# A change to a kernel

A Trainium2 kernel in raw Bass. Each change is traced through the code before it is run; then its result is given, and at the end why.

## The inputs

The reference program's inputs, by name, type and shape:

~~~text
x: float32 [12500, 64]
src: int32 [200000]
dst: int32 [200000]
edge_attr_2: float32 [200000, 2]
edge_type_8: int32 [200000]
L0_gnn_W1: float32 [9, 64, 64]
L0_gnn_root1: float32 [64, 64]
L0_gnn_b1: float32 [64]
L0_gnn_W2: float32 [9, 64, 64]
L0_gnn_root2: float32 [64, 64]
L0_gnn_b2: float32 [64]
L1_gnn_W1: float32 [8, 64, 64]
L1_gnn_root1: float32 [64, 64]
L1_gnn_b1: float32 [64]
L1_gnn_W2: float32 [8, 64, 64]
L1_gnn_root2: float32 [64, 64]
L1_gnn_b2: float32 [64]
~~~

## The kernel

This version passes the check below. Lines that stand in the diff are not repeated here, as marked.

~~~python
from contextlib import ExitStack
import concourse.bass as bass
from concourse import mybir
FP32 = mybir.dt.float32
INT32 = mybir.dt.int32
ALU = mybir.AluOpType
ACT = mybir.ActivationFunctionType
AX = mybir.AxisListType
NODES, EDGES, D = 12500, 200000, 64
P = 128
WINDOW = 128
ROWS = -(-NODES // P)
NODES_UP = ROWS * P
GROUP = 14
# ... lines 15 to 21 stand in the diff
LAYER_K = [SPLINE_K, SPLINE_K, RELATIONS, RELATIONS]
LAYERS = len(LAYER_K)
LAST_N = 1 << 17
MAX_PASSES = -(-(NODES + 1) // WINDOW)
PARTS = [(0, 24), (24, 48), (48, 72), (72, ROWS)]
LONGEST = max(b - a for a, b in PARTS)
BATCH = 8
BATCHES = -(-ROWS // BATCH)
EPS = 1e-5
MUL, ADD, SUB, MAX = ALU.mult, ALU.add, ALU.subtract, ALU.max
BANK = 512
SPLITS = {SPLINE_K: 2, RELATIONS: 1}
assert GROUPS % 2 == 0 and GROUP % CHUNK == 0
def gnn_kernel(nc, x, src, dst, attr, etype, weights, roots, biases, out):
    ctx = ExitStack()
    with ctx:
        def sb(name, shape, dt=FP32):
            return ctx.enter_context(nc.sbuf_tensor(name, shape, dt))
# ... lines 40 to 46 stand in the diff
        rel = sb("rel", [P, TILES])
        srcs = sb("srcs", [P, TILES + 2 * GROUP], INT32)
        relation = sb("relation", [P, TILES])
        rows = sb("rows", [P, 2, GROUP, D])
        index = sb("index", [P, 2, GROUP], INT32)
        coef = sb("coef", [P, GROUP, SPLINE_K])
        relq = sb("relq", [P, GROUP])
        S = sb("S", [P, GROUP, WINDOW])
        M = sb("M", [P, GROUP, SPLINE_K * D])
        A_sb = sb("A_sb", [P, SPLINE_K * D])
        AT_sb = sb("AT_sb", [P, 5, P])
        acc_in = sb("acc_in", [P, D])
        acc_sum = sb("acc_sum", [P, D])
        acc_init = sb("acc_init", [P, ROWS, D])
        flat = M[:, :, :].rearrange("p t n -> p (t n)")
        attr_sb = flat[:, 0:2 * TILES].rearrange("p (a t) -> p a t", a=2)
        etype_sb = flat[:, 2 * TILES:3 * TILES].bitcast(INT32)
        squares = [flat[:, 3 * TILES + i * LONGEST * D:3 * TILES + (i + 1) * LONGEST * D] for i in range(2)]
        dst_sb = acc_init[:, :, :].rearrange("p r f -> p (r f)")[:, 0:TILES].bitcast(INT32)
        hT_sb = sb("hT_sb", [P, 2, 4 * P])
        W_sb = [sb(f"W{l}", [P, 5, D]) for l in range(LAYERS)]
        root_sb = [sb(f"root{l}", [P, 2 * D]) for l in range(LAYERS)]
        bias_sb = [sb(f"bias{l}", [P, D]) for l in range(LAYERS)]
        ident = sb("ident", [P, P])
        node_i = sb("node_i", [P, WINDOW], INT32)
        node = sb("node", [P, WINDOW])
        eps = sb("eps", [P, 1])
        zeros = sb("zeros", [P, D])
        least = sb("least", [P, 2, GROUPS])
        ends = sb("ends", [GROUPS, 2])
        ends_wide = sb("ends_wide", [GROUPS, 2, P])
        ends_i = sb("ends_i", [1, 2, GROUPS], INT32)
        span = sb("span", [1, GROUPS])
        tab = sb("tab", [1, GROUPS, 2], INT32)
        mean = sb("mean", [P, ROWS])
        var = sb("var", [P, ROWS])
        std = sb("std", [P, ROWS])
        A = ctx.enter_context(nc.psum_tensor("A", [P, 2, 1024], FP32))
        AT = ctx.enter_context(nc.psum_tensor("AT", [P, 2, 512], FP32))
        O = ctx.enter_context(nc.psum_tensor("O", [P, 2, 512], FP32))
        s_x = [sem(f"s_x{i}") for i in range(len(PARTS))]
        s_acc_back = [sem(f"s_acc_back{i}") for i in range(len(PARTS))]
        s_edges = [sem(f"s_edges_{n}") for n in ("src", "dst", "attr", "type")]
        s_weights = sem("s_weights")
        s_root_zero = sem("s_root_zero")
        s_const = sem("s_const")
# ... lines 93 to 99 stand in the diff
        s_std = sem("s_std")
        s_h = sem("s_h")
        s_table = sem("s_table")
        s_finished = sem("s_finished")
        s_hT = sem("s_hT")
# ... lines 105 to 110 stand in the diff
        s_tab_ends = sem("s_tab_ends")
        s_tab_wide = sem("s_tab_wide")
        s_tab = sem("s_tab")
        s_index = sem("s_index")
        s_gathered = [[sem(f"s_gathered{a}_{c}") for c in range(CHUNKS)] for a in range(2)]
        s_rel = sem("s_rel")
        s_coef = sem("s_coef")
        s_vec_chunk = sem("s_vec_chunk")
        s_chunk_free = sem("s_chunk_free")
        s_A_sb = sem("s_A_sb")
        s_AT = sem("s_AT")
        s_AT_sb = sem("s_AT_sb")
        s_O = sem("s_O")
# ... lines 124 to 133 stand in the diff
            return reg
        @block.sync
        def _(eng):
            eng.dma_start(dst_sb, dst).then_inc(s_edges[1], 16)
            for i, (a, b) in enumerate(PARTS):
                eng.dma_start(xres[:, a:b, :], node_view(x, a, b)).then_inc(s_x[i], 16)
                if i == 0:
                    eng.dma_start(attr_sb, attr).then_inc(s_edges[2], 16)
            eng.dma_start(etype_sb, etype).then_inc(s_edges[3], 16)
            eng.dma_start(srcs[:, 0:TILES], src).then_inc(s_edges[0], 16)
            eng.dma_start(srcs[:, TILES:], src[:, 0:2 * GROUP]).then_inc(s_edges[0], 16)
            eng.dma_start(acc_in[:, :], x[0:P, :]).then_inc(s_acc_load, 16)
            passes = counter(eng, "sync_passes")
            first_row = counter(eng, "sync_first_row")
            stores = counter(eng, "sync_stores")
            sums = counter(eng, "sync_sums")
            for l in range(LAYERS):
                if l in table:
                    for i, (a, b) in enumerate(PARTS):
                        eng.wait_ge(s_h, len(PARTS) * (l // 2) + i + 1)
                        eng.dma_start(node_view(table[l], a, b), h[:, a:b, :]).then_inc(s_table, 16)
                eng.wait_ge(s_init, BATCHES * (l + 1))
                eng.dma_start(node_view(acc[l], 0, ROWS), acc_init[:, :, :]).then_inc(s_acc_init, 16)
                eng.dma_start(acc[l][NODES_UP:ACC_ROWS, :], zeros[:, :]).then_inc(s_acc_store, 16)
                eng.wait_ge(s_acc_init, 16 * (l + 1))
                if l == 0:
                    eng.wait_ge(s_tab, 1)
                with eng.Fori(0, GROUPS) as g:
                    start = eng.value_load(tab[0:1, bass.ds(g, 1), 0:1].rearrange("p a b -> p (a b)"),
                                           min_val=0, max_val=NODES)
                    count = eng.value_load(tab[0:1, bass.ds(g, 1), 1:2].rearrange("p a b -> p (a b)"),
                                           min_val=1, max_val=MAX_PASSES)
                    eng.reg_mov(first_row, start)
                    with eng.Fori(0, count):
                        n = eng.snap(passes, min_val=0, max_val=LAST_N)
                        window = acc[l][bass.ds(eng.snap(first_row, min_val=0, max_val=NODES), WINDOW), :]
                        eng.reg_mov(stores, n * 16 + 16 * (l + 1))
                        eng.reg_mov(sums, n + (l + 2))
                        eng.wait_ge(s_acc_store, stores)
                        eng.wait_ge(s_sum, sums)
                        eng.dma_start(acc_in[:, :], window).then_inc(s_acc_load, 16)
                        eng.wait_ge(s_sum, n + (l + 3))
                        eng.dma_start(window, acc_sum[:, :]).then_inc(s_acc_store, 16)
                        eng.reg_add(passes, passes, 1)
                        eng.reg_add(first_row, first_row, WINDOW)
# ... lines 179 to 193 stand in the diff
            eng.wait_ge(s_pool, 1)
# ... lines 195 to 232 stand in the diff
            for l in range(LAYERS):
                full, rest = divmod(LAYER_K[l] * D, P)
                eng.dma_start(root_sb[l][0:D, 0:D], roots[l]).then_inc(s_weights, 16)
                eng.dma_start(root_sb[l][D:P, D:2 * D], roots[l]).then_inc(s_weights, 16)
                eng.dma_start(bias_sb[l][:, :], biases[l].rearrange("(a f) -> a f", a=1).to_broadcast([P, D]))\
                   .then_inc(s_weights, 16)
                eng.dma_start(W_sb[l][:, 0:full, :],
                              weights[l][0:full * P, :].rearrange("(c p) f -> p c f", p=P)).then_inc(s_weights, 16)
                if rest:
                    eng.dma_start(W_sb[l][0:rest, full, :], weights[l][full * P:, :]).then_inc(s_weights, 16)
            def norm(done):
                for i, (a, b) in enumerate(PARTS):
                    count = len(PARTS) * done + i
                    eng.wait_ge(s_centred, count + 1)
                    if count >= 2:
                        eng.wait_ge(s_var, count - 1)
                    eng.activation(squares[i % 2][:, 0:(b - a) * D], h[:, a:b, :].rearrange("p r f -> p (r f)"),
                                   ACT.Square).then_inc(s_squares, 1)
                    if i:
                        deviation(done, i - 1)
                deviation(done, len(PARTS) - 1)
            def deviation(done, i):
                a, b = PARTS[i]
                eng.wait_ge(s_var, len(PARTS) * done + i + 1)
                eng.activation(std[:, a:b], var[:, a:b], ACT.Sqrt, bias=eps[:, 0:1], scale=1.0 / D)                   .then_inc(s_std, 1)
            def evacuate_A(l, n):
                eng.wait_ge(s_chunk_free, n * CHUNKS + CHUNKS)
                eng.wait_ge(s_AT, n + (l + 1))
                banks, width = SPLITS[LAYER_K[l]], LAYER_K[l] * D
                eng.activation(A_sb[:, 0:width].rearrange("p (b n) -> p b n", b=banks),
                               A[:, bass.ds((n + 1) % 2, 1), 0:banks * BANK]
                               .rearrange("p a (b n) -> p (a b) n", b=banks)[:, :, 0:width // banks],
                               ACT.Copy).then_inc(s_A_sb, 1)
            def evacuate_AT(l, n):
                full, rest = divmod(LAYER_K[l] * D, P)
                eng.wait_ge(s_AT, n + (l + 2))
                eng.wait_ge(s_O, n + (l + 1))
                last = eng.activation(AT_sb[:, 0:full, :].rearrange("p c n -> p (c n)"),
                                      AT[:, 0, 0:full * P], ACT.Copy)
                if rest:
                    last = eng.activation(AT_sb[0:rest, full, :], AT[0:rest, 1, 0:P], ACT.Copy)
                last.then_inc(s_AT_sb, 1)
# ... lines 275 to 284 stand in the diff
                        eng.wait_ge(s_root, l * BATCHES + b - 1)
                    w = min(BATCH, ROWS - b * BATCH) * D
                    eng.activation(hT_sb[:, b % 2, 0:w], AT[:, b % 2, 0:w], ACT.Relu).then_inc(s_hT_sb, 1)
                if l == 0:
                    eng.wait_ge(s_tab, 1)
                with eng.Fori(0, GROUPS) as g:
                    count = eng.value_load(tab[0:1, bass.ds(g, 1), 1:2].rearrange("p a b -> p (a b)"),
                                           min_val=1, max_val=MAX_PASSES)
                    with eng.Fori(0, count):
                        n = eng.snap(passes, min_val=0, max_val=LAST_N)
                        evacuate_A(l, n)
                        evacuate_AT(l, n)
                        eng.reg_add(passes, passes, 1)
                n = eng.snap(passes, min_val=0, max_val=LAST_N)
                evacuate_A(l, n)
                evacuate_AT(l, n)
        @block.tensor
        def _(eng):
            eng.wait_ge(s_const, 2)
            eng.wait_ge(s_node, 1)
            def transpose_batch(l, b):
                part = next(i for i, (lo, hi) in enumerate(PARTS) if b * BATCH < hi)
                if l in table:
                    eng.wait_ge(s_h, len(PARTS) * (l // 2) + part + 1)
                else:
                    eng.wait_ge(s_acc_back[part], 16 * l)
                if b >= 2:
                    eng.wait_ge(s_hT_sb, l * BATCHES + b - 1)
                n = min(BATCH, ROWS - b * BATCH) // 2
                for t in range(n):
                    r = b * BATCH + 2 * t
                    last = eng.transpose(AT[:, b % 2, t * P:(t + 1) * P],
                                         h[:, r:r + 2, :].rearrange("p r f -> p (r f)"), ident[:, :])
                last.then_inc(s_hT, 1)
            def root_batch(l, b):
                eng.wait_ge(s_hT_sb, l * BATCHES + b + 1)
                if b >= 2:
                    eng.wait_ge(s_init, l * BATCHES + b - 1)
                n = min(BATCH, ROWS - b * BATCH) // 2
                for t in range(n):
                    last = eng.matmul(O[:, b % 2, t * 2 * D:(t + 1) * 2 * D], hT_sb[:, b % 2, t * P:(t + 1) * P],
                                      root_sb[l][:, :], start=True, stop=True)
                last.then_inc(s_root, 1)
            def group_tables():
                eng.wait_ge(s_tab_min, 1)
                for i in range(2):
                    last = eng.transpose(AT[0:GROUPS, 0, i * P:(i + 1) * P], least[:, i, :], ident[:, :])
                last.then_inc(s_tab_T, 1)
                eng.wait_ge(s_tab_ends, 1)
                for i in range(2):
                    last = eng.matmul(O[:, 0, i * P:i * P + GROUPS], ends_wide[:, i, :], ident[0:GROUPS, 0:GROUPS],
                                      start=True, stop=True)
                last.then_inc(s_tab_wide, 1)
            def transpose_A(l, n):
                full, rest = divmod(LAYER_K[l] * D, P)
                eng.wait_ge(s_A_sb, n + (l + 2))
                eng.wait_ge(s_AT_sb, n + (l + 1))
                for c in range(full):
                    last = eng.transpose(AT[:, 0, c * P:(c + 1) * P], A_sb[:, c * P:(c + 1) * P], ident[:, :])
                if rest:
                    last = eng.transpose(AT[0:rest, 1, 0:P], A_sb[:, full * P:full * P + rest], ident[:, :])
                last.then_inc(s_AT, 1)
            def project(l, n):
                full, rest = divmod(LAYER_K[l] * D, P)
                eng.wait_ge(s_AT_sb, n + (l + 2))
                eng.wait_ge(s_sum, n + (l + 1))
                for c in range(full):
                    last = eng.matmul(O[:, 0, 0:D], AT_sb[:, c, :], W_sb[l][:, c, :],
                                      start=(c == 0), stop=(c == full - 1 and not rest))
                if rest:
                    last = eng.matmul(O[:, 0, 0:D], AT_sb[0:rest, full, :], W_sb[l][0:rest, full, :],
                                      start=False, stop=True)
                last.then_inc(s_O, 1)
            passes = counter(eng, "tensor_passes")
            for l in range(LAYERS):
                if l == 0:
                    group_tables()
                    eng.wait_ge(s_tab, 1)
                    eng.wait_ge(s_weights, 16 * sum(4 + (k * D % P > 0) for k in LAYER_K))
                    eng.sem_inc(s_chunk_free, CHUNKS)
                    eng.sem_inc(s_AT, 1)
                    eng.sem_inc(s_O, 1)
                transpose_batch(l, 0)
                for b in range(BATCHES):
                    if b + 1 < BATCHES:
# ... lines 370 to 396 stand in the diff
        @block.vector
        def _(eng):
            steps = [0]
            def step(ins):
                steps[0] += 1
                ins.then_inc(s_v, 1)
            def settled():
                eng.wait_ge(s_v, steps[0])
            for l in range(LAYERS):
                step(eng.memset(root_sb[l][:, :], 0.0))
            settled()
            eng.memset(eps[:, :], EPS).then_inc(s_root_zero, 1)
            eng.memset(zeros[:, :], 0.0)
            eng.memset(A[:, :, :], 0.0).then_inc(s_node, 1)
            eng.wait_ge(s_const, 2)
# ... lines 412 to 419 stand in the diff
                        eng.wait_ge(s_x[i], 16)
                    else:
                        eng.wait_ge(s_acc_back[i], 16 * 2)
                        step(eng.scalar_tensor_tensor(out=xres[:, a:b, :], in0=h[:, a:b, :], scalar=0.0,
                                                      in1=xres[:, a:b, :], op0=MAX, op1=ADD))
# ... lines 425 to 434 stand in the diff
                        scaled(done, i - 2)
                variance(done, len(PARTS) - 1)
                scaled(done, len(PARTS) - 2)
                scaled(done, len(PARTS) - 1)
            def variance(done, i):
                a, b = PARTS[i]
                eng.wait_ge(s_squares, len(PARTS) * done + i + 1)
                eng.tensor_reduce(var[:, a:b], squares[i % 2][:, 0:(b - a) * D].rearrange("p (r f) -> p r f", f=D),
                                  AX.X, ADD).then_inc(s_var, 1)
            def scaled(done, i):
                a, b = PARTS[i]
                eng.wait_ge(s_std, len(PARTS) * done + i + 1)
                step(eng.reciprocal(std[:, a:b], std[:, a:b]))
                settled()
                eng.scalar_tensor_tensor(out=h[:, a:b, :], in0=h[:, a:b, :], scalar=0.0,
                                         in1=wide(std[:, a:b], D), op0=MAX, op1=MUL).then_inc(s_h, 1)
            def group_tables():
                eng.wait_ge(s_edges[1], 16)
                step(eng.tensor_copy(rel[:, :], dst_sb))
                settled()
                by_group = rel[:, :].rearrange("p (g t) -> p g t", t=GROUP)
                step(eng.tensor_reduce(least[:, 0, :], by_group, AX.X, ALU.min))
                eng.tensor_reduce(least[:, 1, :], by_group, AX.X, MAX).then_inc(s_tab_min, 1)
                eng.wait_ge(s_tab_T, 1)
                step(eng.tensor_reduce(ends[:, 0:1], AT[0:GROUPS, 0, 0:P], AX.X, ALU.min))
                step(eng.tensor_reduce(ends[:, 1:2], AT[0:GROUPS, 0, P:2 * P], AX.X, MAX))
                settled()
                eng.tensor_copy(ends_wide[:, :, :], ends[:, :].unsqueeze(2).to_broadcast([GROUPS, 2, P]))\
                   .then_inc(s_tab_ends, 1)
                eng.wait_ge(s_tab_wide, 1)
                step(eng.tensor_tensor(by_group, by_group,
                                       O[:, 0, 0:GROUPS].unsqueeze(2).to_broadcast([P, GROUPS, GROUP]), SUB))
                step(eng.tensor_copy(ends_i[0:1, :, :],
                                     O[0:1, 0, 0:2 * P].rearrange("p (a g) -> p a g", a=2)[:, :, 0:GROUPS]))
                settled()
                step(eng.tensor_tensor(ends_i[0:1, 1, :], ends_i[0:1, 1, :], ends_i[0:1, 0, :], SUB))
                step(eng.tensor_copy(tab[0:1, :, 0], ends_i[0:1, 0, :]))
                settled()
                step(eng.tensor_scalar(ends_i[0:1, 1, :], ends_i[0:1, 1, :], WINDOW.bit_length() - 1, None,
                                       ALU.arith_shift_right))
                settled()
                step(eng.tensor_scalar(span[0:1, :], ends_i[0:1, 1, :], 1.0, None, ADD))
                settled()
                eng.tensor_copy(tab[0:1, :, 1], span[0:1, :]).then_inc(s_tab, 1)
            def group_coef(l, tile0):
                if LAYER_K[l] == SPLINE_K:
                    return eng.tensor_tensor(
                        coef[:, :, :].rearrange("p t (i j) -> p t i j", j=3),
                        basis[:, 0, bass.ds(tile0, GROUP), :].unsqueeze(3).to_broadcast([P, GROUP, 3, 3]),
                        basis[:, 1, bass.ds(tile0, GROUP), :].unsqueeze(2).to_broadcast([P, GROUP, 3, 3]), MUL)
                return eng.tensor_tensor(
                    coef[:, :, 0:RELATIONS],
                    relation[:, bass.ds(tile0, GROUP)].unsqueeze(2).to_broadcast([P, GROUP, RELATIONS]),
                    node[:, 0:RELATIONS].unsqueeze(1).to_broadcast([P, GROUP, RELATIONS]), ALU.is_equal)
            def flush(l, n):
                eng.wait_ge(s_O, n + (l + 2))
                eng.wait_ge(s_acc_load, n * 16 + 16)
                eng.tensor_tensor(acc_sum[:, :], O[:, 0, 0:D], acc_in[:, :], ADD).then_inc(s_sum, 1)
            passes = counter(eng, "vector_passes")
            for l in range(LAYERS):
                if l == 0:
                    group_tables()
                    norm(0)
                    eng.wait_ge(s_edges[0], 32)
                    for side in range(2):
                        eng.tensor_copy(index[:, side, :], srcs[:, side * GROUP:(side + 1) * GROUP])\
                           .then_inc(s_index, 1)
                    eng.wait_ge(s_weights, 16 * sum(4 + (k * D % P > 0) for k in LAYER_K))
                if l == 2:
                    norm(1)
                if l:
                    eng.wait_ge(s_acc_init, 16 * l)
                for b in range(BATCHES):
                    eng.wait_ge(s_root, l * BATCHES + b + 1)
                    r0, r1 = b * BATCH, min(ROWS, (b + 1) * BATCH)
# ... lines 510 to 561 stand in the diff
    import concourse.bacc as bacc
    from concourse.bass_utils import run_bass_kernel_spmd
    def by_tile(a, fill):
# ... lines 565 to 572 stand in the diff
        "x": x,
        "src": by_tile(inputs["src"], 0),
        "dst": by_tile(inputs["dst"], NODES),
        "attr": np.ascontiguousarray(np.moveaxis(by_tile(inputs["edge_attr_2"], 0), 2, 1)),
        "etype": by_tile(inputs["edge_type_8"], 0),
    }
    for part in ("L0", "L1"):
        for n in ("1", "2"):
            w = np.asarray(inputs[f"{part}_gnn_W{n}"])
            arrays[f"W_{part}_{n}"] = np.ascontiguousarray(w.reshape(-1, D))
            arrays[f"root_{part}_{n}"] = np.ascontiguousarray(inputs[f"{part}_gnn_root{n}"])
            arrays[f"b_{part}_{n}"] = np.ascontiguousarray(inputs[f"{part}_gnn_b{n}"])
# ... lines 585 to 591 stand in the diff
               [aps["b_" + s] for s in layers], out)
    got = run_bass_kernel_spmd(nc, [arrays], core_ids=[0])
    return got.results[0]["out"][:NODES]
~~~

## The check

Each version is built for the chip and then run in the instruction-level simulator with its race detector on. The run must end, and the outputs must be finite and agree with the reference within bounds. A version can fail by a data race, a semaphore race, a deadlock, NaN or inf, wrong values, a read of memory that it has not written, or a refusal by the build. The simulator fills memory that was never written with NaN and refuses most reads of bytes that still belong to an earlier tile. The race detector takes semaphore waits and drains, with what follows from them, as order. Queue order serves between TensorE's matmuls and transposes, except in the row-tile case below; on another engine it does not order a compute instruction's write after an earlier compute instruction's read, whatever the distance. It also counts as data races, when nothing orders them, two engines on one PSUM bank and 32-partition quadrant, reads included; two matmuls from different row tiles of one tiling mode into one bank and quadrant; and two Pool instructions in which different Q7 cores both read or both write the same 16 partitions, the cores being counted from each operand's start partition. A wait on an engine's compute instruction covers its earlier compute instructions. Most reads of SBUF or PSUM bytes last written under another tensor's name are refused, padding included.

## Change 1, to the kernel above

~~~diff
--- before.py
+++ after.py
@@ -15,7 +15,8 @@
 CHUNK = 2
 CHUNKS = GROUP // CHUNK
 GROUPS = -(-EDGES // (P * GROUP))
-PAIRS = GROUPS // 2
+PAIRS = GROUPS // 2 - 1
+TAIL = -(-EDGES // P) - (GROUPS - 1) * GROUP
 TILES = GROUPS * GROUP
 ACC_ROWS = NODES_UP + WINDOW
 SPLINE_K, RELATIONS = 9, 8
@@ -40,7 +41,8 @@
         def sem(name):
             return ctx.enter_context(nc.semaphore(name))
         table = {l: nc.dram_tensor(f"table{l}", (NODES_UP, D), FP32, kind="Internal").ap() for l in (0, 2)}
-        acc = [nc.dram_tensor(f"acc{l}", (ACC_ROWS, D), FP32, kind="Internal").ap() for l in range(LAYERS)]
+        acc = [nc.dram_tensor(f"acc{l}", (ACC_ROWS, D), FP32, kind="Internal").ap() for l in range(LAYERS - 1)]
+        acc.append(out)
         xres = sb("xres", [P, ROWS, D])
         h = sb("h", [P, ROWS, D])
         basis = sb("basis", [P, 2, TILES, 3])
@@ -93,7 +95,10 @@
         s_pool = sem("s_pool")
         s_node = sem("s_node")
         s_v = sem("s_v")
+        s_basis_square = sem("s_basis_square")
+        s_basis_linear = sem("s_basis_linear")
         s_basis = sem("s_basis")
+        s_mean = sem("s_mean")
         s_centred = sem("s_centred")
         s_squares = sem("s_squares")
         s_var = sem("s_var")
@@ -105,6 +110,7 @@
         s_hT_sb = sem("s_hT_sb")
         s_root = sem("s_root")
         s_init = sem("s_init")
+        s_init_bias = sem("s_init_bias")
         s_acc_init = sem("s_acc_init")
         s_tab_min = sem("s_tab_min")
         s_tab_T = sem("s_tab_T")
@@ -124,10 +130,20 @@
         s_sum = sem("s_sum")
         s_acc_load = sem("s_acc_load")
         s_acc_store = sem("s_acc_store")
-        s_out = sem("s_out")
         block = ctx.enter_context(nc.Block())
         def node_view(dram, a, b):
             return dram[0:NODES_UP, :].rearrange("(p r) f -> p r f", r=ROWS)[:, a:b, :]
+        def wide(v, n):
+            return v.unsqueeze(2).to_broadcast([P, v.shape[1], n])
+        def tiles_of(c, last):
+            return range(c * CHUNK, min((c + 1) * CHUNK, TAIL if last else GROUP))
+        def chunks_of(last):
+            return -(-TAIL // CHUNK) if last else CHUNKS
+        def chunk_steps(c, last):
+            return CHUNKS - c if c == chunks_of(last) - 1 else 1
+        def gathered(l, side, c, pair, last=False):
+            per_layer = PAIRS * CHUNK + len(tiles_of(c, side == 1))
+            return pair * (16 * CHUNK) + 16 * (l * per_layer + len(tiles_of(c, last)))
         def counter(eng, name):
             reg = eng.alloc_register(name)
             eng.reg_mov(reg, 0)
@@ -179,15 +195,13 @@
                 n = eng.snap(passes, min_val=0, max_val=LAST_N)
                 eng.reg_mov(stores, n * 16 + 16 * (l + 1))
                 eng.wait_ge(s_acc_store, stores)
+                if l == LAYERS - 1:
+                    break
                 eng.sem_inc(s_finished, 1)
                 eng.wait_ge(s_table, 16 * len(PARTS) * (l // 2 + 1))
                 eng.wait_ge(s_root, BATCHES * (l + 1))
                 for i, (a, b) in enumerate(PARTS):
                     eng.dma_start(h[:, a:b, :], node_view(acc[l], a, b)).then_inc(s_acc_back[i], 16)
-            for i, (a, b) in enumerate(PARTS):
-                eng.wait_ge(s_h, 2 * len(PARTS) + i + 1)
-                eng.dma_start(node_view(out, a, b), h[:, a:b, :]).then_inc(s_out, 16)
-            eng.wait_ge(s_out, 16 * len(PARTS))
         @block.gpsimd
         def _(eng):
             eng.memset(ident[:, :], 0.0).then_inc(s_pool, 1)
@@ -195,38 +209,37 @@
             eng.affine_select(out=ident[:, :], in_=ident[:, :], compare_op=ALU.not_equal, fill=1.0,
                               base=0, pattern=[[-1, P]], channel_multiplier=1).then_inc(s_const, 1)
             eng.iota(node_i[:, :], pattern=[[1, WINDOW]], base=0, channel_multiplier=0).then_inc(s_const, 1)
-            b0, b1, b2 = (basis[:, :, :, i] for i in range(3))
-            eng.wait_ge(s_edges[2], 16)
-            eng.tensor_scalar(b0, attr_sb, 0.5, None, MUL).then_inc(s_pool, 1)
-            eng.tensor_tensor(b1, attr_sb, attr_sb, MUL).then_inc(s_pool, 1)
-            eng.wait_ge(s_pool, 3)
-            eng.tensor_tensor(b2, b0, attr_sb, MUL).then_inc(s_pool, 1)
-            eng.tensor_tensor(b1, attr_sb, b1, SUB).then_inc(s_pool, 1)
-            eng.wait_ge(s_pool, 5)
-            eng.tensor_tensor(b0, b2, attr_sb, SUB).then_inc(s_pool, 1)
-            eng.tensor_scalar(b1, b1, 0.5, None, ADD).then_inc(s_basis, 1)
-            eng.wait_ge(s_pool, 6)
-            eng.tensor_scalar(b0, b0, 0.5, None, ADD).then_inc(s_basis, 1)
-            eng.wait_ge(s_edges[3], 16)
-            eng.tensor_copy(relation[:, :], etype_sb).then_inc(s_basis, 1)
+            eng.wait_ge(s_basis_square, 2)
+            eng.tensor_tensor(basis[:, :, :, 1], attr_sb, basis[:, :, :, 1], SUB).then_inc(s_basis_linear, 1)
+            eng.tensor_tensor(basis[:, :, :, 0], basis[:, :, :, 2], attr_sb, SUB).then_inc(s_basis_linear, 1)
             groups = counter(eng, "gpsimd_groups")
             for l in range(LAYERS):
+                if l == 2:
+                    for i, (a, b) in enumerate(PARTS):
+                        eng.wait_ge(s_mean, i + 1)
+                        eng.tensor_tensor(h[:, a:b, :], xres[:, a:b, :], wide(mean[:, a:b], D), SUB)\
+                           .then_inc(s_centred, 1)
                 if l in table:
                     source = table[l]
                     eng.wait_ge(s_table, 16 * len(PARTS) * (l // 2 + 1))
                 else:
                     source = acc[l - 1]
                     eng.wait_ge(s_finished, l)
-                with eng.Fori(0, PAIRS):
-                    for side in range(2):
-                        group = eng.snap(groups, min_val=0, max_val=LAYERS * GROUPS)
-                        eng.wait_ge(s_index, group + 1)
-                        eng.reg_add(groups, groups, 1)
-                        for t in range(GROUP):
+                def gather(side, last=False):
+                    group = eng.snap(groups, min_val=0, max_val=LAYERS * GROUPS)
+                    eng.wait_ge(s_index, group + 1)
+                    eng.reg_add(groups, groups, 1)
+                    for c in range(chunks_of(last)):
+                        for t in tiles_of(c, last):
                             eng.indirect_dma_start(
                                 rows[:, side, t, :], None, source,
                                 bass.IndirectOffsetOnAxis(ap=index[:, side, t:t + 1], axis=0),
-                            ).then_inc(s_gathered[side][t // CHUNK], 16)
+                            ).then_inc(s_gathered[side][c], 16)
+                with eng.Fori(0, PAIRS):
+                    gather(0)
+                    gather(1)
+                gather(0)
+                gather(1, last=True)
         @block.scalar
         def _(eng):
             eng.wait_ge(s_root_zero, 1)
@@ -275,10 +288,19 @@
             eng.wait_ge(s_node, 1)
             eng.sem_inc(s_A_sb, 1)
             eng.sem_inc(s_AT_sb, 1)
+            eng.wait_ge(s_edges[2], 16)
+            eng.activation(basis[:, :, :, 1], attr_sb, ACT.Square).then_inc(s_basis_square, 1)
+            eng.wait_ge(s_basis_square, 1)
+            eng.activation(basis[:, :, :, 2], basis[:, :, :, 1], ACT.Copy, scale=0.5).then_inc(s_basis_square, 1)
             passes = counter(eng, "scalar_passes")
             for l in range(LAYERS):
                 if l in table:
                     norm(l // 2)
+                if l == 0:
+                    eng.wait_ge(s_basis_linear, 2)
+                    eng.activation(basis[:, :, :, 0:2], basis[:, :, :, 0:2], ACT.Copy, bias=0.5).then_inc(s_basis, 1)
+                    eng.wait_ge(s_edges[3], 16)
+                    eng.activation(relation[:, :], etype_sb, ACT.Copy).then_inc(s_basis, 1)
                 for b in range(BATCHES):
                     eng.wait_ge(s_hT, l * BATCHES + b + 1)
                     if b >= 2:
@@ -370,27 +392,30 @@
                         transpose_batch(l, b + 1)
                     root_batch(l, b)
                 banks, width = SPLITS[LAYER_K[l]], LAYER_K[l] * D // SPLITS[LAYER_K[l]]
-                with eng.Fori(0, GROUPS) as g:
+                def group(g, last=False):
                     count = eng.value_load(tab[0:1, bass.ds(g, 1), 1:2].rearrange("p a b -> p (a b)"),
                                            min_val=1, max_val=MAX_PASSES)
                     with eng.Fori(0, count):
                         n = eng.snap(passes, min_val=0, max_val=LAST_N)
                         buf = eng.snap(n % 2, min_val=0, max_val=1)
                         eng.wait_ge(s_A_sb, n + (l + 1))
-                        for c in range(CHUNKS):
-                            eng.wait_ge(s_vec_chunk, n * CHUNKS + (c + 1))
-                            for t in range(c * CHUNK, (c + 1) * CHUNK):
+                        for c in range(chunks_of(last)):
+                            eng.wait_ge(s_vec_chunk, n * CHUNKS + (c + chunk_steps(c, last)))
+                            for t in tiles_of(c, last):
                                 for i in range(banks):
-                                    last = eng.matmul(A[:, bass.ds(buf, 1), i * BANK:i * BANK + width]
+                                    done = eng.matmul(A[:, bass.ds(buf, 1), i * BANK:i * BANK + width]
                                                       .rearrange("p a n -> p (a n)"),
                                                       S[:, t, :], M[:, t, i * width:(i + 1) * width],
-                                                      start=(t == 0), stop=(t == GROUP - 1))
-                            last.then_inc(s_chunk_free, 1)
+                                                      start=(t == 0), stop=(t == (TAIL if last else GROUP) - 1))
+                            done.then_inc(s_chunk_free, chunk_steps(c, last))
                             if c == 1:
                                 transpose_A(l, n)
                             if c == 3:
                                 project(l, n)
                         eng.reg_add(passes, passes, 1)
+                with eng.Fori(0, GROUPS - 1) as g:
+                    group(g)
+                group(GROUPS - 1, last=True)
                 n = eng.snap(passes, min_val=0, max_val=LAST_N)
                 transpose_A(l, n)
                 project(l, n)
@@ -412,8 +437,6 @@
             step(eng.tensor_copy(node[:, :], node_i[:, :]))
             eng.sem_inc(s_sum, 1)
             eng.sem_inc(s_rel, 1)
-            def wide(v, n):
-                return v.unsqueeze(2).to_broadcast([P, v.shape[1], n])
             def norm(done):
                 for i, (a, b) in enumerate(PARTS):
                     if not done:
@@ -425,10 +448,13 @@
                     settled()
                     step(eng.tensor_reduce(mean[:, a:b], xres[:, a:b, :], AX.X, ADD))
                     settled()
-                    step(eng.tensor_scalar(mean[:, a:b], mean[:, a:b], 1.0 / D, None, MUL))
-                    settled()
-                    eng.tensor_tensor(h[:, a:b, :], xres[:, a:b, :], wide(mean[:, a:b], D), SUB)\
-                       .then_inc(s_centred, 1)
+                    if done:
+                        eng.tensor_scalar(mean[:, a:b], mean[:, a:b], 1.0 / D, None, MUL).then_inc(s_mean, 1)
+                    else:
+                        step(eng.tensor_scalar(mean[:, a:b], mean[:, a:b], 1.0 / D, None, MUL))
+                        settled()
+                        eng.tensor_tensor(h[:, a:b, :], xres[:, a:b, :], wide(mean[:, a:b], D), SUB)\
+                           .then_inc(s_centred, 1)
                     if i:
                         variance(done, i - 1)
                     if i > 1:
@@ -510,52 +536,57 @@
                     eng.tensor_tensor(acc_init[:, r0:r1, :],
                                       O[:, b % 2, 0:(r1 - r0) * D].rearrange("p (r f) -> p r f", f=D),
                                       bias_sb[l][:, :].unsqueeze(1).to_broadcast([P, r1 - r0, D]), ADD)\
-                       .then_inc(s_init, 1)
+                       .then_inc(s_init_bias if l == LAYERS - 1 else s_init, 1)
+                    if l == LAYERS - 1:
+                        eng.wait_ge(s_init_bias, b + 1)
+                        eng.tensor_tensor(acc_init[:, r0:r1, :], acc_init[:, r0:r1, :], xres[:, r0:r1, :], ADD)\
+                           .then_inc(s_init, 1)
                 if l == 0:
                     eng.wait_ge(s_basis, 3)
                 ks = LAYER_K[l]
+                def group(g, side, pair, last=False):
+                    count = eng.value_load(tab[0:1, bass.ds(g, 1), 1:2].rearrange("p a b -> p (a b)"),
+                                           min_val=1, max_val=MAX_PASSES)
+                    tile0 = g * GROUP if isinstance(g, int) else eng.snap(g * GROUP, min_val=0, max_val=TILES - GROUP)
+                    n = eng.snap(passes, min_val=0, max_val=LAST_N)
+                    eng.wait_ge(s_rel, n + g + (l * GROUPS + 1))
+                    eng.tensor_copy(relq[:, :], rel[:, bass.ds(tile0, GROUP)]).then_inc(s_rel, 1)
+                    group_coef(l, tile0).then_inc(s_coef, 1)
+                    with eng.Fori(0, count):
+                        n = eng.snap(passes, min_val=0, max_val=LAST_N)
+                        eng.wait_ge(s_rel, n + g + (l * GROUPS + 2))
+                        eng.wait_ge(s_coef, g + (l * GROUPS + 1))
+                        for c in range(chunks_of(last)):
+                            tiles = tiles_of(c, last)
+                            t0, t1 = tiles[0], tiles[-1] + 1
+                            eng.wait_ge(s_chunk_free, n * CHUNKS + (c + 1))
+                            eng.tensor_tensor(S[:, t0:t1, :],
+                                              node[:, :].unsqueeze(1).to_broadcast([P, t1 - t0, WINDOW]),
+                                              relq[:, t0:t1].unsqueeze(2).to_broadcast([P, t1 - t0, WINDOW]),
+                                              ALU.is_equal)
+                            eng.wait_ge(s_gathered[side][c], gathered(l, side, c, pair, last))
+                            for t in tiles:
+                                done = eng.scalar_tensor_tensor(
+                                    out=M[:, t, 0:ks * D].rearrange("p (k f) -> p k f", f=D),
+                                    in0=rows[:, side, t:t + 1, :].to_broadcast([P, ks, D]), scalar=0.0,
+                                    in1=coef[:, t, 0:ks].unsqueeze(2).to_broadcast([P, ks, D]),
+                                    op0=MAX, op1=MUL)
+                            done.then_inc(s_vec_chunk, chunk_steps(c, last))
+                        flush(l, n)
+                        eng.wait_ge(s_vec_chunk, n * CHUNKS + CHUNKS)
+                        eng.tensor_scalar(relq[:, :], relq[:, :], float(WINDOW), None, SUB).then_inc(s_rel, 1)
+                        eng.reg_add(passes, passes, 1)
+                    n = eng.snap(passes, min_val=0, max_val=LAST_N)
+                    eng.wait_ge(s_vec_chunk, n * CHUNKS)
+                    eng.tensor_copy(index[:, side, :], srcs[:, bass.ds(tile0 + 2 * GROUP, GROUP)])\
+                       .then_inc(s_index, 1)
                 with eng.Fori(0, PAIRS) as pair:
                     for side in range(2):
-                        g = eng.snap(pair * 2 + side, min_val=0, max_val=GROUPS - 1)
-                        count = eng.value_load(tab[0:1, bass.ds(g, 1), 1:2].rearrange("p a b -> p (a b)"),
-                                               min_val=1, max_val=MAX_PASSES)
-                        tile0 = eng.snap(g * GROUP, min_val=0, max_val=TILES - GROUP)
-                        n = eng.snap(passes, min_val=0, max_val=LAST_N)
-                        eng.wait_ge(s_rel, n + g + (l * GROUPS + 1))
-                        eng.tensor_copy(relq[:, :], rel[:, bass.ds(tile0, GROUP)]).then_inc(s_rel, 1)
-                        group_coef(l, tile0).then_inc(s_coef, 1)
-                        with eng.Fori(0, count):
-                            n = eng.snap(passes, min_val=0, max_val=LAST_N)
-                            eng.wait_ge(s_rel, n + g + (l * GROUPS + 2))
-                            eng.wait_ge(s_coef, g + (l * GROUPS + 1))
-                            for c in range(CHUNKS):
-                                t0, t1 = c * CHUNK, (c + 1) * CHUNK
-                                eng.wait_ge(s_chunk_free, n * CHUNKS + (c + 1))
-                                eng.tensor_tensor(S[:, t0:t1, :],
-                                                  node[:, :].unsqueeze(1).to_broadcast([P, CHUNK, WINDOW]),
-                                                  relq[:, t0:t1].unsqueeze(2).to_broadcast([P, CHUNK, WINDOW]),
-                                                  ALU.is_equal)
-                                eng.wait_ge(s_gathered[side][c], pair * (16 * CHUNK) + 16 * CHUNK * (l * PAIRS + 1))
-                                for t in range(t0, t1):
-                                    last = eng.scalar_tensor_tensor(
-                                        out=M[:, t, 0:ks * D].rearrange("p (k f) -> p k f", f=D),
-                                        in0=rows[:, side, t:t + 1, :].to_broadcast([P, ks, D]), scalar=0.0,
-                                        in1=coef[:, t, 0:ks].unsqueeze(2).to_broadcast([P, ks, D]),
-                                        op0=MAX, op1=MUL)
-                                last.then_inc(s_vec_chunk, 1)
-                            flush(l, n)
-                            eng.wait_ge(s_vec_chunk, n * CHUNKS + CHUNKS)
-                            eng.tensor_scalar(relq[:, :], relq[:, :], float(WINDOW), None, SUB).then_inc(s_rel, 1)
-                            eng.reg_add(passes, passes, 1)
-                        n = eng.snap(passes, min_val=0, max_val=LAST_N)
-                        eng.wait_ge(s_vec_chunk, n * CHUNKS)
-                        eng.tensor_copy(index[:, side, :], srcs[:, bass.ds(tile0 + 2 * GROUP, GROUP)])\
-                           .then_inc(s_index, 1)
+                        group(eng.snap(pair * 2 + side, min_val=0, max_val=GROUPS - 3), side, pair)
+                group(GROUPS - 2, 0, PAIRS)
+                group(GROUPS - 1, 1, PAIRS, last=True)
                 n = eng.snap(passes, min_val=0, max_val=LAST_N)
                 flush(l, n)
-            for i, (a, b) in enumerate(PARTS):
-                eng.wait_ge(s_acc_back[i], 16 * LAYERS)
-                eng.tensor_tensor(h[:, a:b, :], xres[:, a:b, :], h[:, a:b, :], ADD).then_inc(s_h, 1)
     return nc
 def kernel(**inputs):
     import numpy as np
@@ -565,8 +596,7 @@
         a = np.asarray(a)
         up = np.full((TILES * P,) + a.shape[1:], fill, a.dtype)
         up[:EDGES] = a
-        up = up.reshape((GROUPS, P, GROUP) + a.shape[1:])
-        return np.ascontiguousarray(np.moveaxis(up, 1, 0)).reshape((P, TILES) + a.shape[1:])
+        return np.ascontiguousarray(np.moveaxis(up.reshape((TILES, P) + a.shape[1:]), 1, 0))
     x = np.zeros((NODES_UP, D), np.asarray(inputs["x"]).dtype)
     x[:NODES] = inputs["x"]
     arrays = {
@@ -585,7 +615,7 @@
     nc = bacc.Bacc("TRN2", target_bir_lowering=False, num_devices=1)
     aps = {name: nc.dram_tensor(name, a.shape, mybir.dt.from_np(a.dtype), kind="ExternalInput").ap()
            for name, a in arrays.items()}
-    out = nc.dram_tensor("out", (NODES_UP, D), FP32, kind="ExternalOutput").ap()
+    out = nc.dram_tensor("out", (ACC_ROWS, D), FP32, kind="ExternalOutput").ap()
     layers = [f"{part}_{n}" for part in ("L0", "L1") for n in ("1", "2")]
     gnn_kernel(nc, aps["x"], aps["src"], aps["dst"], aps["attr"], aps["etype"],
                [aps["W_" + s] for s in layers], [aps["root_" + s] for s in layers],
~~~

### Trace

1. The hunks, in order.
- PAIRS becomes `GROUPS // 2 - 1`; TAIL is new.
- `acc[3]` becomes `out`.
- New semaphores: `s_basis_square`, `s_basis_linear`, `s_mean`, `s_init_bias`. `s_out` goes.
- Helpers `tiles_of`, `chunks_of`, `chunk_steps`, `gathered` are added; `wide` moves.
- Sync: `break` in the last layer; the final h stores go.
- GpSimd: the basis chain shrinks to two ops; centring for layer 2 is added; gathers get a shortened last group.
- Scalar: two ops for `basis` before the layers, two after `norm(0)` (`basis`, `relation`).
- Tensor: the last group is peeled, with chunk steps.
- Vector: `s_mean` in norm(1); `xres` added into `acc_init` in layer 3; the group body becomes a function; the final add goes.
- Host: edges laid out tile by tile; `out` has ACC_ROWS rows.

2. Constants. GROUPS = ceil(200000/1792) = 112, TILES = 1568, PAIRS = 55, and ceil(200000/128) = 1563, so TAIL = 1563 - 111*14 = 9. `chunks_of(True)` = 5, with chunks 0 to 3 of two tiles and chunk 4 of tile 8 only. `chunk_steps(4, True)` = 3. Groups covered: 2*55 + 2 = 112, on all three engines.

3. Does the short group keep seven steps per pass? Vector adds 1 four times and then 3 to `s_vec_chunk`. Tensor waits `n * CHUNKS + (c + chunk_steps(c, last))`, which is 7n + 7 at c = 4, and adds 3 to `s_chunk_free`. Both totals are 7. `transpose_A` at c = 1 and `project` at c = 3 still run. A vector wait for 7n + 5 in the next pass needs the 3-step increment, so tile 8 is not overwritten early. Closed.

4. Gather counts. For side 0, per layer 55*2 + 2 = 112 DMAs per chunk, and pair p waits 32p + 16(112l + 2). First trip in layer 0: 32; pair 54: 1760; pair 55: 1792. Side 1, chunk 4: 111 per layer, last wait 1760 + 16(111l + 1), equal to all 111 issued when l = 0. Chunks 5 and 6 of side 1 have 110 per layer. The counts match `gather`.

5. Host layout. Edge e goes to tile e // 128, partition e % 128. Each group of 14 tiles still holds the same 1792 edges, so the group minima and maxima stay. Tiles 9 to 13 of group 111 are all padding and are skipped. The padding half of tile 1562 has dst 12500, a row that `[:NODES]` drops. The index refill at tile0 = 1554 reads srcs up to 1596, equal to TILES + 28. In bounds.

6. The basis chain. Scalar, after `wait_ge(s_edges[2], 16)`, squares `attr_sb` into slot 1, `s_basis_square` = 1; it waits for that, writes half of it into slot 2, `s_basis_square` = 2. GpSimd waits for 2, then writes slot 1 = a - a² and slot 0 = a²/2 - a, `s_basis_linear` = 2. Scalar waits for 2, adds 0.5 to slots 0 and 1. The values are the old ones. All operands are SBUF, which GpSimd can access. The cross-engine read and write pairs on slot 1 lie behind the wait for 2. Values and order hold.

7. Who reads the result of that chain? Scalar's closing lines are:
`eng.activation(basis[:, :, :, 0:2], ..., bias=0.5).then_inc(s_basis, 1)`
`eng.activation(relation[:, :], etype_sb, ACT.Copy).then_inc(s_basis, 1)`
Both stand under `if l == 0`, outside any inner loop, so each runs once. `s_basis` ends at 2. Vector's line in layer 0 is unchanged: `if l == 0:` / `eng.wait_ge(s_basis, 3)`.

8. Could a third increment exist? The former chain had three: on b1 (`+ 0.5`), on b0, and on `relation`. All three are removed with the GpSimd block. The two writes of b0 and b1 are now one activation with one increment. The increments of `s_basis_square` and `s_basis_linear` are on other semaphores. The printed code together with the diff covers every block, and no `sem_inc` names `s_basis`. The value stays at 2 against a wait for 3.

9. Following the stop. Vector gets through `group_tables`, `norm(0)`, the index copies and 13 root batches of layer 0, then stands at the wait. It writes no `S` or `M`, so `s_vec_chunk` stays at 0 and tensor stands at `eng.wait_ge(s_vec_chunk, n * CHUNKS + (c + chunk_steps(c, last)))`, which asks for 1. Scalar passes `evacuate_A` only while its conditions hold: n = 0 wants `s_chunk_free` at 7 (given) and `s_AT` at 1 (given), then `evacuate_AT` wants `s_AT` at 2, which needs tensor. Sync's first pass loads `acc_in` and waits `s_sum` for 3, but `flush` never comes. Every engine but GpSimd is waiting; GpSimd issues the gathers whose index is ready, then waits `s_index` for 3.

10. Does anything fail before that point? `norm(0)` keeps its own vector path. The new `basis` writes go to slots no other engine reads before the stop. `attr_sb` and `etype_sb` take columns 0 to 4703 of `flat`; the squares start at 4704, so `norm(0)` beside the basis ops is disjoint. `tile0` and `g` as plain integers fit the slices and waits. The Trainium skill gives ScalarE `func(scale * in + bias)` with immediates, which fits `bias=0.5` and `scale=0.5`.

11. The remaining places. In layer 3 the in-place add waits `s_init_bias` for b + 1, and `s_init` still gains 13 per layer. Centring on GpSimd reads `xres` and `mean` behind `s_mean`, and `norm(1)` on scalar waits `s_centred` for 5 to 8, four from each engine in order. `out` takes windows up to row 12628 of 12672. These are sound, though never reached.

12. Weighing. The one fault is certain on every schedule: `s_basis` can reach only 2 and vector waits for 3 in layer 0. No earlier race, build rule or value fault shows. The forecast is a deadlock.

Verdict before the run: it deadlocks (chance of passing: 3 in 100).

### Result

The version deadlocked.

~~~text
DeadlockException: Deadlock detected!
simulate(): machine quiescent with 5 timeline(s) still parked — deadlock:
  The program has branches, so an instruction said to be still to come may never run.
  Core 0: DVE is stuck at I-3287 (RegisterMove, just before kernel.py:548): s_basis (Sem120) is 2 and must be >= 3. Everything found on this core that adds to it has run; ACT I-1242 (Activation, kernel.py:303) is the last in program order.
  Core 0: PL is stuck at I-455 (RegisterAlu, just before kernel.py:234): s_index (Sem140) is 2 and must be >= 3. DVE I-3426 (TensorCopy, kernel.py:581) would add 1, but comes 52 instructions after I-3287, where DVE is stuck; 15 more instructions would add to it.
  Core 0: PE is stuck at I-5449 (FusedRegOps, just before kernel.py:406): s_vec_chunk (Sem157) is 0 and must be >= 1. DVE I-3364 (TensorScalarPtr, kernel.py:569) would add 1, but comes 19 instructions after I-3287, where DVE is stuck; 103 more instructions would add to it.
  Core 0: SP is stuck at I-5374 (FusedRegOps, just before kernel.py:190): s_sum (Sem163) is 1 and must be >= 2. DVE I-3415 (TensorTensor, kernel.py:518) would add 1, but comes 46 instructions after I-3287, where DVE is stuck; 19 more instructions would add to it.
  Core 0: ACT is stuck at I-1330 (EventSemaphore, just before kernel.py:283): s_AT (Sem160) is 1 and must be >= 2. PE I-1980 (Matmult, kernel.py:367) would add 1, but comes 17 instructions after I-5449, where PE is stuck; 11 more instructions would add to it.
~~~

## Trying a fix

Steps 7 and 8 found this fault. The DVE line is theirs: `s_basis` stands at 2, its last adder being the ACT activation at kernel.py:303, while `eng.wait_ge(s_basis, 3)` asks for 3. The PL, PE, SP and ACT lines follow from that wait.

~~~diff
--- before.py
+++ after.py
@@ -543,5 +543,5 @@
                            .then_inc(s_init, 1)
                 if l == 0:
-                    eng.wait_ge(s_basis, 3)
+                    eng.wait_ge(s_basis, 2)
                 ks = LAYER_K[l]
                 def group(g, side, pair, last=False):
~~~

Two activations add to `s_basis`, and 2 is reached only after both. The first waited for `s_basis_linear` at 2, so the reads of `attr_sb` are finished before vector overwrites `M`; the second finishes with `etype_sb`. The risk lies in parts that never ran: the short last group, the GpSimd centring and the layer 3 residual add. Their counts and orders, recounted, agree, so a pass is likely. Chance of passing: 91 in 100.

The patched version passed the check.

The pass confirms that the count was the only fault the check met, and it ran the short last group, the GpSimd centring and the layer 3 add for the first time; the patched version was not run on a chip. The patch cures the fault: a wait for 2 still needs both activations. It gives up no overlap and no part of the change, and the printed code shows no other wait on `s_basis` to mend.

## Why change 1 failed

The rule comes from the code and the message: a wait above the total of all increments can never be met. Before the change GpSimd's three increments matched vector's wait.

A chip would hang too: the Trainium skill's page on debugging hangs lists unsatisfiable semaphore waits as a cause of hangs. That is not run.

The trace in hindsight. Steps 7 and 8 hold and decide the case. Two details are false. Step 9: "Sync's first pass loads `acc_in` and waits `s_sum` for 3". With n = 0 and l = 0, `sums` is n + (l + 2) = 2, and `eng.wait_ge(s_sum, sums)` stands before that load, so SP stops at 2 without loading, as its line of the message says. Step 10 says that the new `basis` writes go to slots no other engine reads before the stop. GpSimd reads slots 1 and 2 there, as step 6 says, and what keeps that safe is its `eng.wait_ge(s_basis_square, 2)`. The deadlock supported the conclusion of step 10, that nothing fails earlier, but did not reach the tail counts or step 11. The patched version ran those parts and passed.

To carry over. When a chain of instructions moves to another engine and some are merged into one, recount the increments left on each completion semaphore and compare the total with every unchanged wait on it.
